# A change to a kernel

A Trainium2 kernel in raw Bass. Each change is traced through the code before it is run; then its result is given, and at the end why.

## The inputs

The reference program's inputs, by name, type and shape:

~~~text
x: float32 [128, 128, 256]
adj: int32 [128, 128, 128]
L0_gnn_W: float32 [256, 256]
L0_gnn_a_src: float32 [4, 64]
L0_gnn_a_dst: float32 [4, 64]
L1_gnn_weight: float32 [3, 256, 256]
L1_gnn_w_ih: float32 [768, 256]
L1_gnn_w_hh: float32 [768, 256]
L1_gnn_b_ih: float32 [768]
L1_gnn_b_hh: float32 [768]
L2_gnn_adj: float32 [1]
L2_gnn_weight: float32 [4, 256, 256]
L2_gnn_bias: float32 [256]
L3_gnn_W: float32 [256, 256]
L3_gnn_a: float32 [1, 512]
~~~

## The kernel

This version passes the check below. Parts that the changes do not touch are left out, as marked.

~~~python
from contextlib import ExitStack
import concourse.bass as bass
from concourse import mybir
F32 = mybir.dt.float32
F32R = mybir.dt.float32r
I32 = mybir.dt.int32
ALU = mybir.AluOpType
ACT = mybir.ActivationFunctionType
AX_X, AX_XY = mybir.AxisListType.X, mybir.AxisListType.XY
P = 128
# ... lines 11 to 24 stand in the diff
    "gru_load": ("adjg",), "gru_turn0": ("light",),
    "gru_agg": ("light",), "gru_turn": ("light",), "gru_fin": ("light", "yf"),
    "prep_hh": ("prep",), "prep_ih": ("prep",), "prep_wl": ("prep",), "prep_w3": ("prep",), "prep_mul": ("prep",),
    "scan": ("scan",), "flag": ("light",),
# ... lines 29 to 37 stand in the diff
        out += ["light", "wh"] if a[2] == 0 else ["light"]
    if name == "att_rows":
        out.append("rows")
    if name == "att_direct" and (a[0] == "pre" or a[2] == 0):
# ... lines 42 to 55 left out
gru_z(-1,1,1)  att_exp(post,-3,1)
gru_in(-1,1,1)
gru_agg(0,0,0)
gru_agg(0,0,1)  att_spread(pre,1,0,0)  att_spread(pre,1,0,1)  att_store(post,-3,0)  rel_norm(-2,0)  att_res(post,-3,1)
# ... lines 60 to 84 stand in the diff
gru_z(-1,2,1)
gru_in(-1,2,1)  att_pt(pre,1,1,0)  att_pt(pre,1,1,1)  post_load(-1,0)  gru_n(-1,2,1)  att_norm(pre,1,0)  att_rows(post,-2,1)
        att_spread(post,-2,1,0)
# ... lines 88 to 233 left out
BLOCKED = 6
TURN = 32
# ... lines 236 to 241 left out
def placed(step, t, halves):
    name, a = step[0], step[1:]
    kind, a = (a[:1], a[1:]) if name.startswith("att") else ((), a)
    k = t + a[0]
    if name.startswith("gru"):
        gone = name in ("gru_turn", "gru_fin", "gru_norm") and (k, a[-1]) in ((0, 0), (halves - 1, 1))
        return [] if gone or not 0 <= k < halves else [(name, k) + a[1:]]
# ... lines 249 to 254 stand in the diff
        name, a = step[0], step[1:]
        at = 1 if name.startswith("att") else 0
        return (name,) + a[:at] + (a[at] + (halves if name.startswith("gru") else 2 * halves - 2),) + a[at + 1:]
    first, last = steps_of(FIRST), [from_end(s) for s in steps_of(LAST)]
# ... lines 259 to 273 left out
def bass_gnn_stack(nc, x, adj, L0_gnn_W, L0_gnn_a_src, L0_gnn_a_dst, L1_gnn_weight, L1_gnn_w_ih,
                   L1_gnn_w_hh, L1_gnn_b_ih, L1_gnn_b_hh, L2_gnn_adj, L2_gnn_weight, L2_gnn_bias,
                   L3_gnn_W, L3_gnn_a, out):
    B, N, D = x.shape
    R = L2_gnn_weight.shape[0]
    H0, F0 = L0_gnn_a_src.shape
    C = D // P
    G3 = 3 * D
    NL = L1_gnn_weight.shape[0]
    HALVES, UNITS = B // 4 + 1, B // 2
    assert N == P and C == 2 and B % 8 == 0 and HALVES >= 10 and R == 4 and NL == 3
    order = program_order(HALVES)
# ... lines 286 to 290 left out
    with ExitStack() as ctx:
        def sb(name, shape, dt=F32):
            return ctx.enter_context(nc.sbuf_tensor(name, shape, dt))
        def sem(name):
            return ctx.enter_context(nc.semaphore(name))
        psum = ctx.enter_context(nc.psum_tensor("psum", [P, 8, 512], F32))
        ident = sb("ident", [P, P])
        whh_h, whh_l = sb("whh_h", [P, C, G3], F32R), sb("whh_l", [P, C, G3], F32R)
        wc_h, wc_l = sb("wc_h", [P, NL, C, G3], F32R), sb("wc_l", [P, NL, C, G3], F32R)
# ... lines 300 to 306 stand in the diff
        bias_in = sb("bias_in", [P, 2])
        mhalf = sb("mhalf", [P, 2])
        others = sb("others", [1, 1], I32)
        aug0, aug3 = sb("aug0", [P, C, 2 * H0]), sb("aug3", [P, C, 2])
# ... lines 311 to 329 left out
        adj_t = [sb(f"adj_t{i}", [P, 2 * P]) for i in range(SLOTS["adjt"])]
        hr_t = sb("hr_t", [P, C, 2 * P])
# ... lines 332 to 334 left out
        x3 = [sb(f"x3{i}", [P, 2, D]) for i in range(SLOTS["x3"])]
        out_t, last_hn = sb("out_t", [P, 2, D]), sb("last_hn", [P, 2 * D])
        last_cells = [sb(f"last_{what}0", [P, 2, P]) for what in ("scores", "turned")]
        x1[0], ht[0], y_t[0] = sb("x10", [P, 4, D]), sb("ht0", [P, C, 4 * P]), sb("y_t0", [P, 2, D])
        adj_i = [sb(f"adj_i{i}", [P, 2, P], I32) for i in range(2)]
        xs = [sb(f"x_blocks{i}", [P, C, 2 * P]) for i in range(SLOTS["xs"])]
# ... lines 341 to 347 stand in the diff
        shift = {i: sb(f"shift{i}", [P, 2]) for i in (2, 3)}
# ... lines 349 to 356 left out
        hn = sb("hn", [P, 4, D])
# ... lines 358 to 363 stand in the diff
                self.w_h, self.w_l = w_h, w_l
                cells = heads if heads > 1 else 2
                self.pen = [sb(f"{name}_pen{i}", [P, 2, P]) for i in range(SLOTS[kind + "_pen"])]
# ... lines 367 to 369 left out
                    self.scores = [sb(f"{name}_scores{i}", [P, cells, P]) for i in range(SLOTS[kind + "_t"])]
                    self.turned = [sb(f"{name}_turned{i}", [P, cells, P]) for i in range(SLOTS[kind + "_pt"])]
                    self.hn = sb(f"{name}_hn", [P, 2 * D])
                self.low = [sb(f"{name}_low{i}", [P, cells]) for i in range(SLOTS[kind + "_t"])]
                self.sum, self.inv = (sb(f"{name}_{what}", [P, 2, heads]) for what in ("sum", "inv"))
                self.kept = [nc.dram_tensor(f"{name}_kept{i}", (2, heads, P), F32, kind="Internal").ap() for i in range(2)]
# ... lines 376 to 383 left out
                self.spread = [sem(f"{name}_spread{q}") for q in range(self.qs)]
                self.masked = sem("%s_masked" % name)
                self.leaky = sem("%s_leaky" % name)
                self.shifted = sem("%s_shifted" % name)
                self.prob = sem("%s_prob" % name)
                self.pt_psum = sem("%s_pt_psum" % name)
                self.pt_ready = sem("%s_pt_ready" % name)
                self.pv_psum = sem("%s_pv_psum" % name)
# ... lines 392 to 395 left out
                self.y_ready = sem("%s_y_ready" % name)
# ... lines 397 to 403 stand in the diff
                                         for n in ("stats_ready", "moments_ready", "eps_added", "rstd_ready"))
# ... lines 405 to 410 left out
        s_hr_ps, s_hr, s_yr_ps, s_yr = sem("hr_psum"), sem("hr_ready"), sem("rest_psum"), sem("rest_added")
# ... lines 412 to 416 left out
        s_ph, s_pr, s_pz, s_pi = sem("hn_psum"), sem("r_psum"), sem("z_psum"), sem("in_psum")
# ... lines 418 to 423 stand in the diff
        s_id0, s_id = sem("ident_zeroed"), sem("ident_ready")
        s_w0, s_hh, s_ih, s_wl, s_rest = (sem(f"{n}_loaded") for n in ("w0", "w_hh", "w_ih", "w_layers", "later_weights"))
# ... lines 426 to 430 left out
        s_part = [sem(f"part_loaded{i}") for i in range(SLOTS["scan"])]
        s_scan, s_top, s_top_ps, s_others = sem("parts_scanned"), sem("tops_joined"), sem("top_turned"), sem("others_ready")
        block = ctx.enter_context(nc.Block())
        LIGHT, PREP = psum[:, 0:4, :], psum[:, 4:8, :]
        PIECES = [s for s in order if s[0] in ("prep_hh", "prep_ih", "prep_wl", "prep_w3", "prep_mul")]
        def prepped(eng, *step):
            eng.wait_ge(s_prep_lo, PIECES.index(step) + 1)
# ... lines 438 to 463 left out
        def ring(resource, *step):
            n = uses[(resource,) + step]
            return n % SLOTS[resource], n // SLOTS[resource]
# ... lines 467 to 472 stand in the diff
        def scores_slot(kind, u, q):
            return slot(kind + "_t", "att_spread" if u in ROWED[kind] else "att_direct", kind, u, q)
# ... lines 475 to 480 stand in the diff
        def stand(eng):
            eng.sem_inc(s_stood, 1)
        def last_read(resource, name, *a):
            if name.startswith("att"):
                kind, u, q = a[0], a[1], a[2] if len(a) > 2 else 0
                L = LAY[kind]
# ... lines 487 to 502 stand in the diff
            if name == "post_load":
                return {"adj": (LAY["post"].pen_ready, a[0] + 1), "adjf": (s_adjt_ps, a[0] + 1),
                        "post_pen": (LAY["post"].masked, a[0] + 1)}[resource]
# ... lines 506 to 528 left out
        def take(eng, resource, *step):
            n = uses[(resource,) + step]
            if n >= SLOTS[resource]:
                eng.wait_ge(*last_read(resource, *takers[resource][n - SLOTS[resource]]))
            return n % SLOTS[resource]
        def walk(eng, shares):
            for step in order:
                if step[0] in shares:
                    shares[step[0]](*step[1:])
        def t_slots(kind, u):
            return [(scores_slot(kind, u, q if kind == "pre" else 0), h if kind == "pre" else q, q, h)
# ... lines 540 to 545 stand in the diff
            def pre_load(u):
# ... lines 547 to 558 stand in the diff
            def load_first():
                sp.dma_start(w0_raw[:], L0_gnn_W.rearrange("(c p) o -> p c o", p=P)).then_inc(s_w0, 16)
            def load_hh():
                sp.dma_start(hh_raw[:], L1_gnn_w_hh.rearrange("(m p) d -> p m d", p=P)).then_inc(s_hh, 16)
            def load_ih():
                sp.dma_start(ih_raw[:], L1_gnn_w_ih.rearrange("(m p) d -> p m d", p=P)).then_inc(s_ih, 16)
            def load_wl():
                sp.dma_start(wl_raw[:], L1_gnn_weight.rearrange("l (c p) e -> p l c e", p=P)).then_inc(s_wl, 16)
# ... lines 567 to 573 stand in the diff
                sp.dma_start(parts[i][:], adj[n * size:(n + 1) * size].rearrange("g n m -> n g m")).then_inc(s_part[i], 16)
            def att_rows(kind, u):
                L, i = LAY[kind], slot("rows", "att_rows", kind, u)
                n = rowed(kind, u)
                sp.wait_ge(L.rows_ready, n + 1)
                for spread in L.spread:
                    after(sp, spread, 16 * (n - 1))
                for b in range(P // TURN):
                    rows = score_rows[i][(b + 1) * TURN - L.heads:(b + 1) * TURN]
                    sp.dma_start(L.kept[n % 2][:, :, b * TURN:(b + 1) * TURN].rearrange("q h n -> h q n"), rows).then_inc(L.rows_kept, 16)
            def att_spread(kind, u, q):
                L, i = LAY[kind], rowed(kind, u) % 2
                ti = take(sp, kind + "_t", "att_spread", kind, u, q)
                sp.wait_ge(L.rows_kept, 64 * (rowed(kind, u) + 1))
# ... lines 588 to 595 stand in the diff
            mm, turn = nc.tensor.matmul, nc.tensor.transpose
            any_other = None
            def learn():
                nonlocal any_other
                pe.wait_ge(s_others, 1)
                any_other = pe.value_load(others[0:1, 0:1], min_val=0, max_val=1)
            def flag():
                i = take(pe, "light", "flag")
                pe.wait_ge(s_top, 1)
                turn(LIGHT[0:1, i, 0:P], top[:], ident[:]).then_inc(s_top_ps, 1)
# ... lines 606 to 620 left out
                turn_rows(take(pe, "prep", "prep_ih", j), ih_raw, j)
            def prep_wl(l):
# ... lines 623 to 629 stand in the diff
                prepped(pe, "prep_wl", l)
                prepped(pe, "prep_ih", j)
# ... lines 632 to 643 left out
            def att_xt(kind, u):
# ... lines 645 to 647 left out
                if kind == "pre":
                    if u == 0:
                        pe.wait_ge(s_id, 1)
                    xi, rounds = ring("x", "pre_load", u)
                    pe.wait_ge(s_x[xi], 16 * (rounds + 1))
# ... lines 653 to 660 left out
            def att_wh(kind, u, q):
# ... lines 662 to 669 left out
            def att_direct(kind, u, q):
# ... lines 671 to 673 left out
                cells = [(q, h) for h in range(L.heads)] if kind == "pre" else [(0, 0), (1, 0)]
                for k, (g, h) in enumerate(cells):
                    col = D + L.heads + h
# ... lines 677 to 682 stand in the diff
                for k, (ti, at, _, _) in enumerate(cells):
                    last = turn(LIGHT[:, i, k * P:(k + 1) * P], L.scores[ti][:, at, :], ident[:])
                last.then_inc(L.pt_psum, 1)
            def att_pv(kind, u):
                L, i = LAY[kind], take(pe, "light", "att_pv", kind, u)
                w = slot("wh", "att_wh", kind, u, 0)
                pe.wait_ge(L.pt_ready, L.qs * (u + 1))
                for q in range(2):
                    for h in range(L.heads):
                        pi = slot(kind + "_pt", "att_pt", kind, u, q if kind == "pre" else 0)
# ... lines 693 to 695 left out
                last.then_inc(L.pv_psum, 1)
            def rel_adjt(u):
                i = take(pe, "light", "rel_adjt", u)
                pe.wait_ge(s_adjf, u + 1)
                for q in range(2):
                    last = turn(LIGHT[:, i, q * P:(q + 1) * P], adj_f[:, q, :], ident[:])
                last.then_inc(s_adjt_ps, 1)
# ... lines 703 to 708 left out
            def rel_h1(u):
                i = take(pe, "light", "rel_h1", u)
                pe.wait_ge(s_x2, u + 1)
                pe.wait_ge(s_mt1, u + 1)
                neighbours(LIGHT[:, i, :], u, mt1).then_inc(s_h1_ps, 1)
            def rel_y1(u):
# ... lines 715 to 718 left out
                for q in range(2):
                    rows = slice(q * P, (q + 1) * P)
                    last = three(LIGHT[:, i, q * D:(q + 1) * D], [((h1_h[:, c, rows], h1_l[:, c, rows]), (wr1_h[:, c, :], wr1_l[:, c, :]))
                                                                  for c in range(C)])
# ... lines 723 to 730 stand in the diff
                        pe.wait_ge(s_mtr, n)
                        if r > 2:
# ... lines 733 to 741 stand in the diff
                i = take(pe, "light", "gru_turn0", k, c)
                pe.wait_ge(s_x1, units(k)[-1] + 1)
                for q in each(k):
                    last = turn(LIGHT[:, i, q * P:(q + 1) * P], x1[k % 3][:, q, c * P:(c + 1) * P], ident[:])
# ... lines 746 to 766 left out
            def gru_hn(k, l, c):
# ... lines 768 to 775 left out
            def gru_rzh(k, l, c):
                after(pe, s_r, half_of_turn(k, l, c) - 1)
                accumulate(R_PS[:, nodes_of(k)], gate_terms(rows_of(0, c), whh_h, whh_l, ht_h[k % 2], ht_l[k % 2], nodes_of(k)), True, False)
                after(pe, s_z, half_of_turn(k, l, c) - 1)
                accumulate(Z_PS[:, nodes_of(k)], gate_terms(rows_of(1, c), whh_h, whh_l, ht_h[k % 2], ht_l[k % 2], nodes_of(k)), True, False)
            def gru_r(k, l, c):
                if c == 0:
                    pe.wait_ge(s_ag_l, half_of_turn(k, l, 1))
                accumulate(R_PS[:, nodes_of(k)], gate_terms(rows_of(0, c), wc_h[:, l], wc_l[:, l], ag_h, ag_l, nodes_of(k)), False, True).then_inc(s_pr, 1)
            def gru_z(k, l, c):
                accumulate(Z_PS[:, nodes_of(k)], gate_terms(rows_of(1, c), wc_h[:, l], wc_l[:, l], ag_h, ag_l, nodes_of(k)), False, True).then_inc(s_pz, 1)
            def gru_in(k, l, c):
                after(pe, s_t2, half_of_turn(k, l, c) - 1)
                accumulate(IN_PS[:, nodes_of(k)], gate_terms(rows_of(2, c), wc_h[:, l], wc_l[:, l], ag_h, ag_l, nodes_of(k)), True, True).then_inc(s_pi, 1)
# ... lines 790 to 795 left out
            def gru_turn(k, l, hf):
                pe.wait_ge(s_hnew, half_of_turn(k, l, 1))
                turn_back(take(pe, "light", "gru_turn", k, l, hf), k, hf, s_nd_ps)
# ... lines 799 to 807 left out
        def _(act):
            f = nc.scalar.activation
            any_other = None
# ... lines 811 to 818 left out
            def learn():
                nonlocal any_other
                act.wait_ge(s_others, 1)
                any_other = act.value_load(others[0:1, 0:1], min_val=0, max_val=1)
            def prep_first():
                act.wait_ge(s_w0, 16)
                f(w0_h[:, :, 0:D], w0_raw[:], ACT.Copy).then_inc(s_first_hi, 1)
# ... lines 826 to 832 stand in the diff
                act.wait_ge(s_last_pr, 4)
                f(w3_h[:, :, D:D + 2], aug3[:], ACT.Copy).then_inc(s_last_hi, 1)
            def high(dst, src, *step, scale=1.0):
                act.wait_ge(s_prep_ps, PIECES.index(step) + 1)
# ... lines 837 to 849 left out
            def att_xt(kind, u):
# ... lines 851 to 857 stand in the diff
                    src = LIGHT[:, slot("light", "att_xt", kind, u), :]
                f(xt_h[:].rearrange("p c n -> p (c n)"), src, ACT.Copy).then_inc(L.xt_high, 1)
            def att_wh(kind, u, q):
                L, i = LAY[kind], slot("light", "att_wh", kind, u, q)
                if q == 0:
                    take(act, "wh", "att_wh", kind, u, 0)
                w = slot("wh", "att_wh", kind, u, 0)
                act.wait_ge(L.wh_psum, 2 * u + q + 1)
                f(wh[w][:, q, 0:L.cols], LIGHT[:, i, 0:L.cols], ACT.Copy).then_inc(L.wh_ready, 1)
            def att_direct(kind, u, q):
# ... lines 868 to 870 left out
                act.wait_ge(L.sc_psum, DIRECT[kind].index((u, q)) + 1)
                cells = [(q, h) for h in range(L.heads)] if kind == "pre" else [(0, 0), (1, 0)]
                for k, (g, h) in enumerate(cells):
                    f(L.scores[ti][:, k, :], LIGHT[:, i, k * P:(k + 1) * P], ACT.Identity,
                      bias=wh[w][:, g, D + h:D + h + 1]).then_inc(L.shifted, 1)
            def att_scores(kind, u, q):
# ... lines 877 to 881 left out
                for k, (g, h) in enumerate(cells):
                    f(L.scores[ti][:, k, :], L.scores[ti][:, k, :], ACT.Identity, bias=wh[w][:, g, D + h:D + h + 1]).then_inc(L.shifted, 1)
            def att_prob(kind, u):
                L = LAY[kind]
                after(act, L.inv_ready, u)
                for ti, at, q, h in t_slots(kind, u):
                    if at == 0:
                        act.wait_ge(L.masked, L.qs * u + (q if L.qs == 2 else 0) + 1)
                    f(L.scores[ti][:, at, :], L.scores[ti][:, at, :], ACT.Exp, bias=L.low[ti][:, at:at + 1], scale=-1.0,
                      accum_out=L.sum[:, q, h:h + 1]).then_inc(L.prob, 1)
            def att_pt(kind, u, q):
                if kind == "pre" and q == 1:
# ... lines 894 to 900 stand in the diff
                L = LAY[kind]
                take(act, kind + "_y", "att_exp", kind, u)
                act.wait_ge(L.hn_ready, u + 1)
                f(y_t[Y_OF[kind]][:].rearrange("p q d -> p (q d)"), L.hn[:], ACT.Exp).then_inc(L.ex_ready, 1)
            def rel_adjt(u):
                i = slot("light", "rel_adjt", u)
                ai = take(act, "adjt", "rel_adjt", u)
                act.wait_ge(s_adjt_ps, u + 1)
                f(adj_t[ai][:], LIGHT[:, i, 0:2 * P], ACT.Copy).then_inc(s_adjt, 1)
            def rel_h1(u):
                i = slot("light", "rel_h1", u)
                take(act, "h1", "rel_h1", u)
                act.wait_ge(s_h1_ps, u + 1)
                f(h1_h[:].rearrange("p c n -> p (c n)"), LIGHT[:, i, :], ACT.Copy).then_inc(s_h1h, 1)
            def rel_rest(u):
                i = slot("light", "rel_rest", u)
                with act.If(any_other > 0):
                    for r in range(2, R + 1):
                        act.wait_ge(s_hr_ps, (R - 1) * u + r - 1)
                        f(hr_t[:].rearrange("p c n -> p (c n)"), LIGHT[:, i, :], ACT.Copy).then_inc(s_hr, 1)
            def gru_turn0(k, c):
                i = slot("light", "gru_turn0", k, c)
                act.wait_ge(s_turn_ps, 2 * k + c + 1)
                f(ht[k % 2][:, c, nodes_of(k)], LIGHT[:, i, nodes_of(k)], ACT.Copy).then_inc(s_ht0, 1)
            def gru_agg(k, l, c):
# ... lines 926 to 929 left out
                f(ag_h[:, c, nodes_of(k)], LIGHT[:, i, nodes_of(k)], ACT.Copy).then_inc(s_ag_h, 1)
            def gru_hn(k, l, c):
                if k == 0 and l == 0:
                    act.wait_ge(s_bias, 4)
                act.wait_ge(s_ph, half_of_turn(k, l, c))
                after(act, s_n, half_of_turn(k, l, c) - 2)
                f(g_hn[c][:, nodes_of(k)], HN_PS[:, nodes_of(k)], ACT.Identity, bias=bias_hn[:, c:c + 1]).then_inc(s_hnb, 1)
            def gru_r(k, l, c):
                act.wait_ge(s_pr, half_of_turn(k, l, c))
                after(act, s_t1, half_of_turn(k, l, c) - 1)
                f(g_r[:, nodes_of(k)], R_PS[:, nodes_of(k)], ACT.Tanh, bias=bias_rz[:, c:c + 1], scale=0.5).then_inc(s_r, 1)
            def gru_z(k, l, c):
                act.wait_ge(s_pz, half_of_turn(k, l, c))
                f(g_z[c][:, nodes_of(k)], Z_PS[:, nodes_of(k)], ACT.Tanh, bias=bias_rz[:, 2 + c:3 + c], scale=0.5).then_inc(s_z, 1)
# ... lines 944 to 947 left out
            def gru_turn(k, l, hf):
                i = slot("light", "gru_turn", k, l, hf)
                if hf == 0 or k == 0:
                    take(act, "nodes", "gru_turn", k, l, hf)
                act.wait_ge(s_nd_ps, turned_back(k, l, hf))
                f(hn[:, 2 * hf:2 * hf + 2, :].rearrange("p q d -> p (q d)"), LIGHT[:, i, :], ACT.Copy).then_inc(s_nd, 1)
# ... lines 954 to 974 left out
        def _(dve):
            tt, stt, ts = nc.vector.tensor_tensor, nc.vector.scalar_tensor_tensor, nc.vector.tensor_scalar
            any_other = None
            def learn():
                nonlocal any_other
                dve.wait_ge(s_others, 1)
                any_other = dve.value_load(others[0:1, 0:1], min_val=0, max_val=1)
            def scan(n):
                i, rounds = ring("scan", "scan", n)
                dve.wait_ge(s_part[i], 16 * (rounds + 1))
                nc.vector.tensor_reduce(tops[:, n:n + 1], parts[i][:], AX_XY, ALU.max).then_inc(s_scan, 1)
            def flag():
# ... lines 987 to 989 left out
                nc.vector.tensor_reduce(topT[:], LIGHT[0:1, slot("light", "flag"), 0:P], AX_X, ALU.max).then_inc(s_top, 1)
                dve.wait_ge(s_top, 2)
                ts(others[:], topT[:], 2.0, None, ALU.is_ge).then_inc(s_others, 1)
            def score_columns(aug, rows, heads, w, scratch, semaphore):
# ... lines 994 to 1000 left out
            def prep_first():
# ... lines 1002 to 1007 left out
                tt(w0_l[:, :, D:D + 2 * H0], aug0[:], w0_h[:, :, D:D + 2 * H0].bitcast(F32), ALU.subtract).then_inc(s_first, 1)
# ... lines 1009 to 1019 left out
            def prep_hh(j):
                i = slot("prep", "prep_hh", j)
                dve.wait_ge(s_prep_hi, PIECES.index(("prep_hh", j)) + 1)
                stt(columns(whh_l, j), bank_columns(i, j), 1.0 if j < C else 0.5, columns(whh_h, j).bitcast(F32),
                    ALU.mult, ALU.subtract).then_inc(s_prep_lo, 1)
            def rest(dst, src, *step):
                dve.wait_ge(s_prep_hi, PIECES.index(step) + 1)
# ... lines 1027 to 1033 left out
            def prep_mul(l, j):
                i = slot("prep", "prep_mul", l, j)
                dve.wait_ge(s_prep_hi, PIECES.index(("prep_mul", l, j)) + 1)
# ... lines 1037 to 1043 left out
                ts(bias_rz[:], bias_rz[:], 0.5, None, ALU.mult).then_inc(s_bias, 1)
            def att_xt(kind, u):
# ... lines 1046 to 1052 stand in the diff
                    src = LIGHT[:, slot("light", "att_xt", kind, u), :]
                dve.wait_ge(L.xt_high, u + 1)
                tt(xt_l[:].rearrange("p c n -> p (c n)"), src, xt_h[:].rearrange("p c n -> p (c n)").bitcast(F32),
                   ALU.subtract).then_inc(L.xt_low, 1)
            def att_rows(kind, u):
                L, r = LAY[kind], take(dve, "rows", "att_rows", kind, u)
                w = slot("wh", "att_wh", kind, u, 0)
                dve.wait_ge(L.wh_ready, 2 * u + 2)
                end = D + 2 * L.heads
                nc.vector.transpose(score_rows[r][:], wh[w][:, :, end - TURN:end]).then_inc(L.rows_ready, 1)
            def att_scores(kind, u, q):
                L = LAY[kind]
                ti = scores_slot(kind, u, q)
                pi = slot(kind + "_pen", kind + "_load", u)
                n = L.heads if kind == "pre" else 2
                scores = L.scores[ti][:, 0:n, :].rearrange("p h n -> p (h n)")
                dve.wait_ge(L.shifted, scores_done(L, u, q))
                stt(scores, scores, 1.0 / ALPHA, scores, ALU.mult, ALU.min).then_inc(L.leaky, 1)
                dve.wait_ge(L.pen_ready, u + 1)
                dve.wait_ge(L.leaky, L.qs * u + q + 1)
# ... lines 1073 to 1077 left out
                                                          accum_out=L.low[ti][:, k:k + 1])
                last.then_inc(L.masked, 1)
# ... lines 1080 to 1090 stand in the diff
                nc.vector.reciprocal(L.inv[:], L.sum[:]).then_inc(L.inv_ready, 1)
                take(dve, kind + "_hn", "att_pv", kind, u)
                dve.wait_ge(L.pv_psum, u + 1)
# ... lines 1094 to 1132 left out
            def rel_h1(u):
                i = slot("light", "rel_h1", u)
                dve.wait_ge(s_h1h, u + 1)
                tt(h1_l[:].rearrange("p c n -> p (c n)"), LIGHT[:, i, :], h1_h[:].rearrange("p c n -> p (c n)").bitcast(F32),
                   ALU.subtract).then_inc(s_h1l, 1)
            def rel_y1(u):
# ... lines 1139 to 1143 left out
                tt(y_t[yi][:], LIGHT[:, i, :].rearrange("p (q d) -> p q d", q=2), x2_b[:], ALU.add).then_inc(s_rel_y, 1)
            def rel_rest(u):
# ... lines 1146 to 1148 left out
                with dve.If(any_other > 0):
                    for r in range(2, R + 1):
                        n = (R - 1) * u + r - 1
                        dve.wait_ge(s_yr_ps, n)
                        tt(y_t[2][:], LIGHT[:, i, :].rearrange("p (q d) -> p q d", q=2), y_t[2][:], ALU.add).then_inc(s_yr, 1)
# ... lines 1154 to 1167 left out
            def gru_z(k, l, c):
                dve.wait_ge(s_hnb, half_of_turn(k, l, c))
                dve.wait_ge(s_r, half_of_turn(k, l, c))
                stt(g_hn[c][:, nodes_of(k)], g_r[:, nodes_of(k)], 1.0, g_hn[c][:, nodes_of(k)], ALU.add, ALU.mult).then_inc(s_t1, 1)
            def gru_in(k, l, c):
                n = half_of_turn(k, l, c)
                dve.wait_ge(s_t1, n)
                dve.wait_ge(s_pi, n)
                tt(g_hn[c][:, nodes_of(k)], IN_PS[:, nodes_of(k)], g_hn[c][:, nodes_of(k)], ALU.add).then_inc(s_t2, 1)
            def gru_new(k, l, c):
# ... lines 1178 to 1184 left out
            def gru_split(k, l):
                dve.wait_ge(s_hnew, half_of_turn(k, l, 1))
                nc.vector.tensor_copy(ht_h[k % 2][:, :, nodes_of(k)], ht[k % 2][:, :, nodes_of(k)]).then_inc(s_ht_h, 1)
# ... lines 1188 to 1202 left out
        def _(pool):
            ts, tt = nc.gpsimd.tensor_scalar, nc.gpsimd.tensor_tensor
            any_other = None
# ... lines 1206 to 1211 left out
            def learn():
                nonlocal any_other
                pool.wait_ge(s_others, 1)
                any_other = pool.value_load(others[0:1, 0:1], min_val=0, max_val=1)
            def load(u, kind):
                L = LAY[kind]
                i, rounds = ring("adj", kind + "_load", u)
# ... lines 1219 to 1223 left out
                pi = take(pool, kind + "_pen", kind + "_load", u)
# ... lines 1225 to 1241 left out
            def rel_rest(u):
# ... lines 1243 to 1260 left out
            def gru_load(k):
# ... lines 1262 to 1266 left out
            def gru_split(k, l):
                pool.wait_ge(s_ht_h, 2 * k + l + 1)
                tt(ht_l[k % 2][:, :, nodes_of(k)], ht[k % 2][:, :, nodes_of(k)], ht_h[k % 2][:, :, nodes_of(k)].bitcast(F32), ALU.subtract).then_inc(s_ht_l, 1)
# ... lines 1270 to 1280 left out
def kernel(**inputs):
# ... lines 1282 to 1287 left out
    for name in _INS:
        a = _np.ascontiguousarray(inputs[name])
        arrays[f"in_{name}_dram"] = a
        args.append(nc.dram_tensor(f"in_{name}_dram", a.shape, _mybir.dt.from_np(a.dtype), kind="ExternalInput").ap())
# ... lines 1292 to 1296 left out
~~~

## The check

Each version is built for the chip and then run in the instruction-level simulator with its race detector on. The run must end, and the outputs must be finite and agree with the reference within bounds. A version can fail by a data race, a semaphore race, a deadlock, NaN or inf, wrong values, a read of memory that it has not written, or a refusal by the build. The simulator fills memory that was never written with NaN and refuses most reads of bytes that still belong to an earlier tile.

## Change 1, to the kernel above

~~~diff
--- before.py
+++ after.py
@@ -11,14 +11,14 @@
 MASKED = 1.0e30
 EPS = 1.0e-5
 ALPHA = 0.2
-SLOTS = {"light": 4, "adj": 2, "x": 2, "xt": 1, "wh": 2,
+SLOTS = {"light": 4, "adj": 2, "x": 2, "xt": 1, "wh": 3,
          "pre_pen": 1, "rows": 2, "pre_t": 2, "pre_pt": 2, "pre_hn": 1, "pre_y": 1,
-         "post_pen": 2, "post_t": 1, "post_pt": 1, "post_hn": 1, "post_y": 1, "x2s": 1, "h1": 1, "mt": 1, "adjt": 2, "x3": 2, "xs": 2,
+         "post_pen": 2, "post_t": 1, "post_pt": 1, "post_hn": 1, "post_y": 1, "x2s": 1, "h1": 1, "mt": 1, "adjt": 2, "x3": 2, "xs": 3,
          "adjg": 1, "nodes": 1, "agg": 1, "prep": 4, "scan": 3, "adjf": 1, "out": 1, "yr": 1, "yf": 1, "x1": 3}
 TAKES = {
     "pre_load": ("adj", "x", "pre_pen"), "post_load": ("adj", "post_pen", "adjf"),
-    "att_xt": ("xt",), "x_blocks": ("xs",), "att_direct": ("light",),
-    "att_pt": ("light",), "att_pv": ("light",),
+    "att_xt": ("xt",), "x_blocks": ("xs",), "pt_blocks": ("xs",), "att_direct": ("light",),
+    "att_pv": ("light",),
     "rel_adjt": ("light", "adjt"), "rel_bias": ("x2s",), "rel_mask": ("mt",),
     "rel_h1": ("light", "h1"), "rel_y1": ("light", "yr"),
     "rel_rest": ("light",), "rel_norm": ("x3",),
@@ -29,9 +29,13 @@
 }
 def blocked(kind, u):
     return kind == "pre" and u >= BLOCKED
+def scratched(kind, u, q):
+    return kind == "pre" and u >= BLOCKED and q == 1
 def takes(step):
     name, a = step[0], step[1:]
     out = list(TAKES.get(name, ()))
+    if name == "att_pt" and not scratched(*a):
+        out.append("light")
     if name == "att_xt" and not blocked(*a):
         out.append("light")
     if name == "att_wh":
@@ -60,25 +64,25 @@
         att_scores(pre,1,0,0)  att_scores(pre,1,0,1)  pre_load(1,1)
 gru_hn(0,0,0)
 gru_rzh(0,0,0)  gru_n(-1,1,1)  att_xt(post,-2,0)
-gru_r(0,0,0)  att_prob(pre,1,0)  rel_adjt(-2,1)
-gru_z(0,0,0)
+gru_r(0,0,0)  att_prob(pre,1,0)  pt_keep(1,0)  rel_adjt(-2,1)
+gru_z(0,0,0)  pt_blocks(1,0)
 gru_in(0,0,0)
-gru_hn(0,0,1)  att_pt(pre,1,0,0)  att_wh(post,-2,0,0)  gru_new(-1,1,1)  gru_split(-1,1)  att_pt(pre,1,0,1)
+gru_hn(0,0,1)  att_pt(pre,1,0,0)  att_wh(post,-2,0,0)  gru_new(-1,1,1)  gru_split(-1,1)
         att_wh(post,-2,0,1)  att_rows(post,-2,0)  att_spread(post,-2,0,0)  att_xt(pre,1,1)  rel_mask(-2,1)  gru_n(0,0,0)
-gru_rzh(0,0,1)  gru_turn(-1,1,0)  att_pv(pre,1,0)  gru_new(0,0,0)  att_wh(pre,1,1,0)  att_wh(pre,1,1,1)  att_rows(pre,1,1)
-        rel_h1(-2,1)  att_exp(pre,1,0)  gru_turn(-1,1,1)
+gru_rzh(0,0,1)  gru_turn(-1,1,0)  gru_new(0,0,0)  att_wh(pre,1,1,0)  att_wh(pre,1,1,1)  att_rows(pre,1,1)
+        rel_h1(-2,1)  gru_turn(-1,1,1)
 gru_r(0,0,1)  att_norm(post,-3,1)  rel_y1(-2,1)  att_spread(pre,1,1,0)  att_scores(post,-2,0,0)
-gru_z(0,0,1)  rel_rest(-2,1)
-gru_in(0,0,1)
+gru_z(0,0,1)  rel_rest(-2,1)  att_pt(pre,1,0,1)
+gru_in(0,0,1)  att_pv(pre,1,0)  att_exp(pre,1,0)
 gru_agg(-1,2,0)  att_prob(post,-2,0)  att_res(pre,1,0)  att_store(post,-3,1)  gru_n(0,0,1)  rel_norm(-2,1)
 gru_agg(-1,2,1)
 gru_hn(-1,2,0)  att_pt(post,-2,0,0)
 gru_rzh(-1,2,0)  att_xt(post,-2,1)  gru_new(0,0,1)  gru_split(0,0)  att_pv(post,-2,0)  att_spread(pre,1,1,1)
         att_scores(pre,1,1,0)  att_scores(pre,1,1,1)
 gru_r(-1,2,0)
-gru_z(-1,2,0)  att_wh(post,-2,1,0)  att_wh(post,-2,1,1)  att_exp(post,-2,0)  att_prob(pre,1,1)  x_blocks(2,0)  pre_load(2,0)
+gru_z(-1,2,0)  att_wh(post,-2,1,0)  att_wh(post,-2,1,1)  att_exp(post,-2,0)  att_prob(pre,1,1)  pt_keep(1,1)  x_blocks(2,0)  pre_load(2,0)
         gru_n(-1,2,0)
-gru_in(-1,2,0)
+gru_in(-1,2,0)  pt_blocks(1,1)
 gru_hn(-1,2,1)  gru_turn(0,0,0)  gru_turn(0,0,1)  gru_load(1)
 gru_rzh(-1,2,1)  att_res(post,-2,0)  gru_new(-1,2,0)
 gru_r(-1,2,1)
@@ -249,6 +253,8 @@
     u = 2 * k - 1 + a[1]
     if name == "x_blocks" and not blocked("pre", u):
         return []
+    if name in ("pt_keep", "pt_blocks") and not scratched("pre", u, 1):
+        return []
     return [(name,) + kind + (u,) + a[2:]] if 0 <= u < 2 * halves - 2 else []
 def program_order(halves):
     def from_end(step):
@@ -300,7 +306,7 @@
         w0_h, w0_l = sb("w0_h", [P, C, D + 2 * H0], F32R), sb("w0_l", [P, C, D + 2 * H0], F32R)
         w3_h, w3_l = sb("w3_h", [P, C, D + 2], F32R), sb("w3_l", [P, C, D + 2], F32R)
         wr1_h, wr1_l = sb("wr1_h", [P, C, D], F32R), sb("wr1_l", [P, C, D], F32R)
-        wrs = sb("wrs", [P, R - 1, C, D])
+        wr_other = sb("wr_other", [P, C, D])
         bias_rel = sb("bias_rel", [P, D])
         bias_rz = sb("bias_rz", [P, 4])
         bias_hn = sb("bias_hn", [P, 2])
@@ -341,7 +347,7 @@
         xt_f = sb("xt_f", [P, C, 2 * P])
         x_in = [sb(f"x_in{i}", [P, 2, D]) for i in range(2)]
         xt_h, xt_l = sb("xt_h", [P, C, 2 * P], F32R), sb("xt_l", [P, C, 2 * P], F32R)
-        wh = [sb(f"wh{i}", [P, 2, D + 2 * H0]) for i in range(2)]
+        wh = [sb(f"wh{i}", [P, 2, D + 2 * H0]) for i in range(SLOTS["wh"])]
         stats = [sb(f"stats{i}", [P, 2, 6]) for i in range(4)]
         moments = [sb(f"moments{i}", [P, 2, 2]) for i in range(4)]
         rstd = [sb(f"rstd{i}", [P, 2]) for i in range(4)]
@@ -358,6 +364,8 @@
         ag_h, ag_l = sb("ag_h", [P, C, 4 * P], F32R), sb("ag_l", [P, C, 4 * P], F32R)
         score_rows = [sb(f"score_rows{i}", [P, 2, TURN]) for i in range(SLOTS["rows"])]
         Y_OF = {"pre": 0, "post": 1}
+        pt_kept = [nc.dram_tensor(f"pt_kept{i}", (P, H0, P), F32, kind="Internal").ap() for i in range(2)]
+        s_pt_kept = sem("probabilities_kept")
         class Layer:
             def __init__(self, kind, name, heads, w_h, w_l):
                 self.heads, self.f, self.cols, self.qs = heads, D // heads, D + 2 * heads, 2 if heads > 1 else 1
@@ -397,7 +405,7 @@
                 self.pen_ready = sem("%s_pen_ready" % name)
         LAY = {"pre": Layer("pre", "first", H0, w0_h, w0_l), "post": Layer("post", "last", 1, w3_h, w3_l)}
         s_x = [sem(f"x_loaded{i}") for i in range(2)]
-        s_xs, s_xturned = [sem(f"x_blocks_loaded{i}") for i in range(2)], sem("x_turned")
+        s_xs, s_xturned = [sem(f"x_blocks_loaded{i}") for i in range(SLOTS["xs"])], sem("x_turned")
         s_adj = [sem(f"adj_loaded{i}") for i in range(2)]
         s_adjg, s_edges, s_adjf = sem("adjg_loaded"), sem("edges_ready"), sem("adjf_ready")
         s_stats, s_mom, s_eps, s_rstd = ([sem(f"{n}{i}") for i in range(4)]
@@ -418,6 +426,7 @@
         s_hnb, s_r, s_z, s_t1, s_t2, s_n = (sem(n) for n in ("hn_biased", "r_ready", "z_ready", "rh_ready", "cand_sum", "n_ready"))
         s_d, s_e, s_hnew = sem("diff_ready"), sem("zdiff_ready"), sem("h_new")
         s_fin_ps, s_fin_y = sem("final_psum"), sem("final_y")
+        s_wr = sem("other_weights_loaded")
         s_rested = sem("relations_added")
         s_half = sem("exponent_ready")
         s_stood = sem("waits_stood")
@@ -467,6 +476,7 @@
         def slot(resource, *step):
             return ring(resource, *step)[0]
         ROWED = {kind: [s[2] for s in order if s[:2] == ("att_rows", kind)] for kind in ("pre", "post")}
+        TURNED = [s for s in order if s[0] == "att_xt" and blocked(*s[1:]) or s[0] == "att_pt" and scratched(*s[1:])]
         DIRECT = {kind: [s[2:] for s in order if s[:2] == ("att_direct", kind)] for kind in ("pre", "post")}
         def rowed(kind, u):
             return ROWED[kind].index(u)
@@ -475,6 +485,8 @@
         def scores_done(L, u, q):
             n = L.heads if L.qs == 2 else 2
             return 2 * L.heads * u + n * (q + 1)
+        def turned_on_pe(kind, u, q):
+            return min(u, BLOCKED) + u + q + 1 if kind == "pre" else u + 1
         def after(eng, semaphore, value):
             if value > 0:
                 eng.wait_ge(semaphore, value)
@@ -487,16 +499,18 @@
                 return {
                     ("light", "att_xt"): (L.xt_low, u + 1), ("light", "att_wh"): (L.wh_ready, 2 * u + q + 1),
                     ("rows", "att_rows"): (L.rows_kept, u in ROWED[kind] and 64 * (rowed(kind, u) + 1)),
-                    ("light", "att_direct"): (L.shifted, scores_done(L, u, q)), (kind + "_t", "att_direct"): (L.pt_psum, L.qs * u + q + 1),
+                    ("light", "att_direct"): (L.shifted, scores_done(L, u, q)), (kind + "_t", "att_direct"): (L.pt_psum, turned_on_pe(kind, u, q)),
                     ("light", "att_pt"): (L.pt_ready, L.qs * u + q + 1), ("light", "att_pv"): (L.hn_ready, u + 1),
                     ("xt", "att_xt"): (L.wh_psum, 2 * u + 2), ("wh", "att_wh"): (L.pv_psum, u + 1),
-                    (kind + "_t", "att_spread"): (L.pt_psum, L.qs * u + q + 1), (kind + "_pt", "att_pt"): (L.pv_psum, u + 1),
+                    (kind + "_t", "att_spread"): (s_pt_kept, 16 * (u - BLOCKED + 1)) if scratched(kind, u, q) else (L.pt_psum, turned_on_pe(kind, u, q)), (kind + "_pt", "att_pt"): (L.pv_psum, u + 1),
                     (kind + "_hn", "att_pv"): (L.y_ready, u + 1),
                     ("pre_y", "att_exp"): (s_x1, u + 1), ("post_y", "att_exp"): (s_outn, u + 1),
                     ("out", "att_norm"): (s_out, 16 * (u + 1)), ("x1", "att_norm"): (s_fin_y, units(half_of(u))[-1] + 1),
                 }[resource, name]
             if name == "x_blocks":
-                return s_xturned, a[0] - BLOCKED + 1
+                return s_xturned, TURNED.index(("att_xt", "pre", a[0])) + 1
+            if name == "pt_blocks":
+                return s_xturned, TURNED.index(("att_pt", "pre", a[0], 1)) + 1
             if name == "pre_load":
                 return {"adj": (LAY["pre"].pen_ready, a[0] + 1), "x": (LAY["pre"].min_ready, a[0] + 1),
                         "pre_pen": (LAY["pre"].masked, 2 * a[0] + 2)}[resource]
@@ -540,6 +554,7 @@
                     for q in range(2) for h in range(LAY[kind].heads)]
         @block.sync
         def _(sp):
+            any_other = None
             def load_adj(name, u):
                 i = take(sp, "adj", name, u)
                 sp.dma_start(adj_i[i][:], adj[2 * u:2 * u + 2].rearrange("g n m -> n g m")).then_inc(s_adj[i], 16)
@@ -547,12 +562,25 @@
                 load_adj("pre_load", u)
                 i = take(sp, "x", "pre_load", u)
                 sp.dma_start(x_in[i][:], x[2 * u:2 * u + 2].rearrange("g n d -> n g d")).then_inc(s_x[i], 16)
+            def pt_keep(u):
+                L = LAY["pre"]
+                sp.wait_ge(L.prob, 2 * L.heads * (u + 1))
+                if scratched("pre", u - 2, 1):
+                    sp.wait_ge(L.pt_ready, 2 * u - 2)
+                sp.dma_start(pt_kept[u % 2], L.scores[scores_slot("pre", u, 1)][:]).then_inc(s_pt_kept, 16)
+            def pt_blocks(u):
+                i = take(sp, "xs", "pt_blocks", u)
+                sp.wait_ge(s_pt_kept, 16 * (u - BLOCKED + 1))
+                blocks = pt_kept[u % 2].rearrange("(b i) h (a j) -> a i h b j", i=TURN, j=TURN)
+                for a in range(P // TURN):
+                    sp.dma_start(xs[i][a * TURN:(a + 1) * TURN].rearrange("i c n -> i (c n)").rearrange("i (h b j) -> i h b j", h=H0, j=TURN),
+                                 blocks[a]).then_inc(s_xs[i], 16)
             def x_blocks(u):
                 i = take(sp, "xs", "x_blocks", u)
-                blocks = x[2 * u:2 * u + 2].rearrange("g (b i) (c f j) -> c f i g b j", i=TURN, f=P // TURN, j=TURN)
-                for c in range(C):
-                    for g in range(P // TURN):
-                        sp.dma_start(xs[i][g * TURN:(g + 1) * TURN, c, :], blocks[c, g].rearrange("i g b j -> i (g b) j")).then_inc(s_xs[i], 16)
+                blocks = x[2 * u:2 * u + 2].rearrange("g (b i) (c f j) -> f i c g b j", i=TURN, f=P // TURN, j=TURN)
+                for f in range(P // TURN):
+                    sp.dma_start(xs[i][f * TURN:(f + 1) * TURN].rearrange("i c (m j) -> i c m j", j=TURN),
+                                 blocks[f].rearrange("i c g b j -> i c (g b) j")).then_inc(s_xs[i], 16)
             def gru_load(k):
                 take(sp, "adjg", "gru_load", k)
                 sp.dma_start(adj_g[:, graphs(k), :], adj[2 * units(k)[0]:2 * units(k)[-1] + 2].rearrange("g n m -> n g m")).then_inc(s_adjg, 16)
@@ -567,7 +595,6 @@
             def load_rest():
                 sp.dma_start(w3_raw[:], L3_gnn_W.rearrange("(o p) i -> p o i", p=P)).then_inc(s_rest, 16)
                 sp.dma_start(wr1_raw[:], L2_gnn_weight[0].rearrange("(c p) o -> p c o", p=P)).then_inc(s_rest, 16)
-                sp.dma_start(wrs[:], L2_gnn_weight[1:R].rearrange("r (c p) o -> p r c o", p=P)).then_inc(s_rest, 16)
             def scan(n):
                 i = take(sp, "scan", "scan", n)
                 size = B // SCANS
@@ -588,8 +615,17 @@
                 n = L.heads if kind == "pre" else 2
                 kept = L.kept[i][q:q + 1].rearrange("a h n -> a (h n)") if kind == "pre" else L.kept[i].rearrange("q h n -> h (q n)")
                 sp.dma_start(L.scores[ti][:, 0:n, :].rearrange("p h n -> p (h n)"), kept.broadcast_to([P, n * P])).then_inc(L.spread[q], 16)
-            walk(sp, {"att_rows": att_rows, "att_spread": att_spread, "load_first": load_first, "load_hh": load_hh, "load_ih": load_ih, "load_wl": load_wl, "load_rest": load_rest,
-                      "scan": scan, "pre_load": pre_load, "x_blocks": x_blocks, "post_load": lambda u: load_adj("post_load", u), "gru_load": gru_load})
+            def learn():
+                nonlocal any_other
+                sp.wait_ge(s_others, 1)
+                any_other = sp.value_load(others[0:1, 0:1], min_val=0, max_val=1)
+            def rel_rest(u):
+                with sp.If(any_other > 0):
+                    for r in range(2, R + 1):
+                        after(sp, s_yr_ps, (R - 1) * u + r - 2)
+                        sp.dma_start(wr_other[:], L2_gnn_weight[r - 1].rearrange("(c p) o -> p c o", p=P)).then_inc(s_wr, 16)
+            walk(sp, {"learn": learn, "rel_rest": rel_rest, "att_rows": att_rows, "att_spread": att_spread, "load_first": load_first, "load_hh": load_hh, "load_ih": load_ih, "load_wl": load_wl, "load_rest": load_rest,
+                      "scan": scan, "pre_load": pre_load, "x_blocks": x_blocks, "pt_keep": pt_keep, "pt_blocks": pt_blocks, "post_load": lambda u: load_adj("post_load", u), "gru_load": gru_load})
             sp.wait_ge(s_out, 16 * UNITS)
         @block.tensor
         def _(pe):
@@ -623,7 +659,7 @@
                 pe.wait_ge(s_wl, 16)
                 turn_square(take(pe, "prep", "prep_wl", l), wl_raw[:, l])
             def prep_w3():
-                pe.wait_ge(s_rest, 48)
+                pe.wait_ge(s_rest, 32)
                 turn_square(take(pe, "prep", "prep_w3"), w3_raw)
             def prep_mul(l, j):
                 i = take(pe, "prep", "prep_mul", l, j)
@@ -677,6 +713,8 @@
                     last = turn(LIGHT[:, i, k * P:(k + 1) * P], wh[w][:, g, col:col + 1].to_broadcast([P, P]), ident[:])
                 last.then_inc(L.sc_psum, 1)
             def att_pt(kind, u, q):
+                if scratched(kind, u, q):
+                    return
                 L, i = LAY[kind], take(pe, "light", "att_pt", kind, u, q)
                 cells = [s for s in t_slots(kind, u) if kind == "post" or s[2] == q]
                 pe.wait_ge(L.prob, 2 * L.heads * u + (L.heads * (q + 1) if kind == "pre" else 2))
@@ -723,8 +761,6 @@
                 last.then_inc(s_y_ps, 1)
             def rel_rest(u):
                 i = take(pe, "light", "rel_rest", u)
-                if u == 0:
-                    pe.wait_ge(s_rest, 48)
                 with pe.If(any_other > 0):
                     for r in range(2, R + 1):
                         n = (R - 1) * u + r - 1
@@ -733,9 +769,10 @@
                             pe.wait_ge(s_yr, n + -1)
                         neighbours(LIGHT[:, i, :], u, mtr).then_inc(s_hr_ps, 1)
                         pe.wait_ge(s_hr, n)
+                        pe.wait_ge(s_wr, 16 * n)
                         for q in range(2):
                             for c in range(C):
-                                last = mm(LIGHT[:, i, q * D:(q + 1) * D], hr_t[:, c, q * P:(q + 1) * P], wrs[:, r - 2, c, :],
+                                last = mm(LIGHT[:, i, q * D:(q + 1) * D], hr_t[:, c, q * P:(q + 1) * P], wr_other[:, c, :],
                                           start=(c == 0), stop=(c == C - 1))
                         last.then_inc(s_yr_ps, 1)
             def gru_turn0(k, c):
@@ -826,7 +863,7 @@
                 act.wait_ge(s_first_pr, 4)
                 f(w0_h[:, :, D:D + 2 * H0], aug0[:], ACT.Copy).then_inc(s_first_hi, 1)
             def prep_last():
-                act.wait_ge(s_rest, 48)
+                act.wait_ge(s_rest, 32)
                 f(wr1_h[:], wr1_raw[:], ACT.Copy).then_inc(s_last_hi, 1)
                 prepped(act, "prep_w3")
                 f(w3_h[:, :, 0:D], w3T[:], ACT.Copy).then_inc(s_last_hi, 1)
@@ -851,7 +888,7 @@
                 L = LAY[kind]
                 take(act, "xt", "att_xt", kind, u)
                 if blocked(kind, u):
-                    act.wait_ge(s_xturned, u - BLOCKED + 1)
+                    act.wait_ge(s_xturned, TURNED.index(("att_xt", kind, u)) + 1)
                     src = xt_f[:].rearrange("p c n -> p (c n)")
                 else:
                     act.wait_ge(L.xt_psum, u + 1)
@@ -894,7 +931,7 @@
                     return
                 L, i = LAY[kind], slot("light", "att_pt", kind, u, q)
                 pi = take(act, kind + "_pt", "att_pt", kind, u, q)
-                act.wait_ge(L.pt_psum, L.qs * u + q + 1)
+                act.wait_ge(L.pt_psum, turned_on_pe(kind, u, q))
                 n = L.heads if kind == "pre" else 2
                 f(L.turned[pi][:, 0:n, :].rearrange("p h n -> p (h n)"), LIGHT[:, i, 0:n * P], ACT.Copy).then_inc(L.pt_ready, 1)
             def att_exp(kind, u):
@@ -1046,7 +1083,7 @@
                 L = LAY[kind]
                 if blocked(kind, u):
                     i, rounds = ring("xs", "x_blocks", u)
-                    dve.wait_ge(s_xs[i], 128 * (rounds + 1))
+                    dve.wait_ge(s_xs[i], 64 * (rounds + 1))
                     nc.vector.transpose(xt_f[:], xs[i][:]).then_inc(s_xturned, 1)
                     src = xt_f[:].rearrange("p c n -> p (c n)")
                 else:
@@ -1080,11 +1117,20 @@
             def att_pt(kind, u, q):
                 if kind == "post" or q == 0:
                     return
-                L, i = LAY[kind], slot("light", "att_pt", kind, u, q)
+                L = LAY[kind]
                 pi = take(dve, kind + "_pt", "att_pt", kind, u, q)
                 dve.wait_ge(L.pt_ready, 2 * u + 1)
-                dve.wait_ge(L.pt_psum, 2 * u + q + 1)
-                nc.vector.tensor_copy(L.turned[pi][:].rearrange("p h n -> p (h n)"), LIGHT[:, i, :]).then_inc(L.pt_ready, 1)
+                turned = L.turned[pi][:].rearrange("p h n -> p (h n)")
+                if scratched(kind, u, q):
+                    i, rounds = ring("xs", "pt_blocks", u)
+                    dve.wait_ge(s_xs[i], 64 * (rounds + 1))
+                    nc.vector.transpose(turned, xs[i][:].rearrange("p c n -> p (c n)")).then_inc(s_xturned, 1)
+                    dve.wait_ge(s_xturned, TURNED.index(("att_pt", kind, u, q)) + 1)
+                    dve.sem_inc(L.pt_ready, 1)
+                else:
+                    i = slot("light", "att_pt", kind, u, q)
+                    dve.wait_ge(L.pt_psum, 2 * u + q + 1)
+                    nc.vector.tensor_copy(turned, LIGHT[:, i, :]).then_inc(L.pt_ready, 1)
             def att_pv(kind, u):
                 L, i = LAY[kind], slot("light", "att_pv", kind, u)
                 dve.wait_ge(L.prob, 2 * L.heads * (u + 1))
~~~

### Trace

1. The hunks in order.
   - `SLOTS`: "wh" 2 to 3, "xs" 2 to 3. `TAKES` gains "pt_blocks" on "xs"; "att_pt" leaves the table.
   - `scratched` is new; `takes` gives att_pt a LIGHT bank only if not scratched.
   - The program gains `pt_keep`, `pt_blocks` and moves `att_pt(pre,1,0,1)`, `att_pv(pre,1,0)`, `att_exp(pre,1,0)` later. `placed` drops the new steps for unscratched units.
   - `wrs` becomes `wr_other`; `wh` and `s_xs` follow SLOTS; DRAM `pt_kept` x2, semaphores `s_pt_kept`, `s_wr`.
   - `TURNED` and `turned_on_pe` number `s_xturned` and `pt_psum`; `last_read` follows them.
   - SP gains `pt_keep`, `pt_blocks`, `learn`, `rel_rest`; `x_blocks` goes from 8 DMAs to 4; `load_rest` loses one.
   - PE skips scratched att_pt, waits `s_rest` at 32 and uses `wr_other`. ACT follows the new counts. DVE att_pt gets a transpose branch, and att_xt waits 64 per round.

2. Does `pt_psum` count right? PE increments once per att_pt not scratched. `turned_on_pe` is `min(u, BLOCKED) + u + q + 1`. For u=5, q=1: 5+5+2 = 12. For u=6, q=0: 13. For u=7, q=0: 14. PE skips (6,1), so these are the true ordinals. ACT handles q=0 only, DVE waits `2 * u + q + 1` only in the branch u<6. The release of a scratched scores slot uses `s_pt_kept` for att_spread. The `att_direct` entry has no such branch, but whether a late pre unit uses att_direct depends on lines left out.

3. Does the scores buffer survive until it is kept? `pt_keep(u)` waits `L.prob` at `2 * L.heads * (u + 1)`, all eight exponentials of the unit with four heads, then copies slot (u,1). The next writer is `att_spread(pre,u+1,1)`, whose take waits `s_pt_kept` at `16 * (u - BLOCKED + 1)`: 16 for u=6. SP waits for that number in `pt_blocks(u)` already, before `pt_keep(u+1)` is issued, so partial increments of two DMAs never mix, which is the warning the Trainium skill gives in "DMA: Bandwidth & Descriptors". Closed by that wait.

4. Is the DRAM scratch reused safely? `pt_kept[u % 2]` is written by u=6 and u=8. For u=8 SP waits `L.pt_ready` at `2 * u - 2` = 14, the count after unit 6's q=1. DVE raises that after `s_xs` (the read DMAs have landed) and after its transpose. For u=6 and 7 `scratched("pre", u - 2, 1)` is false, and no earlier unit used the buffer. Ordered.

5. Is the transposition right? `blocks[a]` has element (i,h,b,j) = P[32b+i, h, 32a+j], placed at partition 32a+i, column (h,b,j). The DVE transposes 32 by 32 blocks independently (Trainium skill, "VectorE: DVE Perf Modes"), giving partition 32a+j, column (h,b,i): the wanted turned[m,h,n] with m=32a+j, n=32b+i. Sizes: C*2P = 512 = 4*4*32, and `turned` holds four cells of 128. Values agree with a PE transpose. Both operands are fp32 SBUF tiles starting at partition 0.

6. Does the x side still match? Formerly 8 DMAs wrote `xs[i][g*32.., c, :]`; now 4 DMAs, one per f, write both c. The element at partition 32f+i, (c, (g b), j) is x[g, 32b+i, c*128+32f+j], as before. 4*16 = 64 agrees with `64 * (rounds + 1)`, and pt_blocks also adds 64 per use, so a shared slot counts evenly.

7. Is a DMA of four dimensions legal? The source is i (step 256), c (128), m (8192), j (1); pt_blocks has i (512), h (128), b (16384), j. Printed passing DMAs need at most three, and the former code split c away. The destination walks partitions only in dim 0, as the Trainium skill requires, and the last dim is a contiguous 128 bytes. The skill does not give a limit of DMA dimensions; its tensor layout for engine instructions is 4-D. This remains open as a build risk.

8. Can the xs ring stall? SP takes slots in program order: x_blocks and pt_blocks alternate around `pt_blocks(1,0)`, `x_blocks(2,0)`, `pt_blocks(1,1)`. The take of use n waits for use n-3 through `s_xturned` at its index in `TURNED`, and TURNED is built from `order`, the order in which DVE walks the same att_xt and att_pt. `att_pt(pre,1,0,1)` sits at gru_z(0,0,1), before `pt_blocks(1,1)` after gru_in(-1,2,0). No waiting loop shows in the printed steps. The other x_blocks position is left out.

9. Does `pt_ready` mix its two raisers? DVE waits `2 * u + 1` from ACT, transposes with `s_xturned`, waits that count, then does `dve.sem_inc(L.pt_ready, 1)`. A sequencer increment alone would not mean completion, but the wait on the transpose's own semaphore precedes it. ACT's next increment, (u+1,0), follows PE's `att_pt(u+1,0)`, which PE issues after `att_pv(u)` waited `2(u+1)`. The counts cannot swap.

10. Does the moved att_pv starve wh? Takes run pre(1,0), post(-2,0), pre(1,1), post(-2,1). The last needs `pv_psum` of pre(1,0); `att_pv(pre,1,0)` stands at gru_in(0,0,1), before post(-2,1) at gru_z(-1,2,0). `att_prob(pre,1,1)` needs `inv_ready` of pre(1,0), raised in that same att_pv, also earlier. Three buffers are allocated by `range(SLOTS["wh"])`.

11. Are the relation weights ordered? SP waits `s_yr_ps` at n-1 before reloading; u=0, r=2 gives 0 and no wait. PE waits `s_wr` at `16 * n` before the matmul; for u=1, r=2, n=4, so 64 after four loads. One DMA is in flight at a time. PE cannot pass n until SP has loaded it, and SP needs only PE's n-1. SP's `any_other` is read in `learn` after `s_others`; `learn` is a step in the walk.

12. `s_rest` now reaches 32, and the printed waits for 48 in prep_w3 and prep_last become 32; that of rel_rest goes with the `wrs` it guarded. Space per partition: -6144 + 2048 for weights, +2048 for xs, +2112 for wh, a net +64 bytes; the full total cannot be formed. Three semaphores are added.

13. Weighing: no data race, semaphore race or cycle was found in the printed lines. The riskiest new access is the DVE read of `xs` filled from `pt_kept`, closed by SP's `s_pt_kept` wait and the DVE's `s_xs` wait at 64. What is left is the DMA written with four dimensions and the 64 bytes, both build matters. The forecast is a pass, with a refusal by the build as the main alternative.

Verdict before the run: it passes the check (chance of passing: 77 in 100).

### Result

The version passed the check. It also gave the right result on a Trainium2 chip.

## Why change 1 passed

A near version deadlocked:

~~~text
DeadlockException: Deadlock detected!
simulate(): machine quiescent with 9 timeline(s) still parked — deadlock:
  Core 0: ACT waits for PE, PE waits for ACT.
  The program has branches, so an instruction said to be still to come may never run.
  Core 0: ACT is stuck at I-22428 (EventSemaphore, just before kernel.py:894): first_pv_psum (Sem117) is 7 and must be >= 8. PE I-4388 (Matmult, kernel.py:722) would add 1, but comes 61 instructions after I-4316, where PE is stuck; 56 more instructions would add to it.
[cut]
~~~

From that version to this one (the hunks that bear on the fault; 10 others are left out):

~~~diff
--- before.py
+++ after.py
@@ -12,7 +12,7 @@
 EPS = 1.0e-5
 ALPHA = 0.2
-SLOTS = {"light": 4, "adj": 2, "x": 2, "xt": 1, "wh": 2,
+SLOTS = {"light": 4, "adj": 2, "x": 2, "xt": 1, "wh": 3,
          "pre_pen": 1, "rows": 2, "pre_t": 2, "pre_pt": 2, "pre_hn": 1, "pre_y": 1,
-         "post_pen": 2, "post_t": 1, "post_pt": 1, "post_hn": 1, "post_y": 1, "x2s": 1, "h1": 1, "mt": 1, "adjt": 2, "x3": 2, "xs": 2,
+         "post_pen": 2, "post_t": 1, "post_pt": 1, "post_hn": 1, "post_y": 1, "x2s": 1, "h1": 1, "mt": 1, "adjt": 2, "x3": 2, "xs": 3,
          "adjg": 1, "nodes": 1, "agg": 1, "prep": 4, "scan": 3, "adjf": 1, "out": 1, "yr": 1, "yf": 1, "x1": 3}
 TAKES = {
@@ -348,5 +348,5 @@
         x_in = [sb(f"x_in{i}", [P, 2, D]) for i in range(2)]
         xt_h, xt_l = sb("xt_h", [P, C, 2 * P], F32R), sb("xt_l", [P, C, 2 * P], F32R)
-        wh = [sb(f"wh{i}", [P, 2, D + 2 * H0]) for i in range(2)]
+        wh = [sb(f"wh{i}", [P, 2, D + 2 * H0]) for i in range(SLOTS["wh"])]
         stats = [sb(f"stats{i}", [P, 2, 6]) for i in range(4)]
         moments = [sb(f"moments{i}", [P, 2, 2]) for i in range(4)]
~~~

The easiest break is the `wh` ring. The change moves `att_pv(pre,1,0)` from the `gru_rzh(0,0,1)` line to the `gru_in(0,0,1)` line, after `att_wh(pre,1,1,0)`. At t = 3 the ring is taken, after pre 7, by post 1, pre 8, post 2. ACT's `take(act, "wh", ...)` waits for the use `SLOTS[resource]` places back, by `("wh", "att_wh"): (L.pv_psum, u + 1)`.

With `"wh": 2`, pre 8 must wait for pre 7's att_pv, which PE reaches only later. The message shows this: ACT stuck "just before kernel.py:894", which fits att_wh's activation: that stands at line 903 of this version, nine lines lower, and att_pv's matmuls stand nine to eleven lines below the message's 722, a like shift that the left-out hunks can explain; with `first_pv_psum` at 7, needing 8; PE's I-4388 would add it but lies 61 instructions past where PE is stuck, waiting for ACT. PE's exact wait is cut; likely a LIGHT bank or other result ACT still owes. At t = 2, post(-2,0) does not exist, so pre 6 only waits for pre 4; hence the stop falls at 8.

With `"wh": 3` and `range(SLOTS["wh"])` buffers, pre 8 reaches back to the use before pre 7, and post 2 to pre 7, whose att_pv precedes it even after the move. In the kernel before the change two slots sufficed because att_pv stood before `att_wh(pre,1,1,0)`. The rule comes from the code; the message confirms the cycle.

The trace in hindsight. The forecast was right. Step 10 decided it: it lists the four takes and finds `att_pv(pre,1,0)` ahead of post(-2,1), the binding pair with three slots. It did not work out that two slots would have locked at pre(1,1), and step 13 ranked the `xs` read as riskier. The recounts agree: 14 for unit 7's `pt_psum`, 14 for `pt_ready` at u = 8, 64 for `s_xs`, a net +64 bytes, three semaphores. The result settles step 7's doubt about the DMAs of `x_blocks` and `pt_blocks` and step 12's about space: the build took both, and the chip gave the right result. Steps 2, 8 and 10 leaned partly on left-out program lines: late att_direct units, the other x_blocks and the first att_wh.

To carry over. When a reader that frees a ring slot is moved later in a static program order, list that ring's takes by the unit for a steady trip. Check that the freeing step still precedes the take `SLOTS` places on; if not, and the freeing step cannot be reached until the engine at that take has gone on, the ring needs another slot and another buffer, or the freeing step a place ahead of that take again, by moving either of the two.
